# A change to a kernel

A Trainium2 kernel in raw Bass. Each change is traced through the code before it is run; then its result is given, and at the end why.

## The kernel

This version passes the check below. Parts that the changes do not touch are left out, as marked.

~~~python
import concourse.bass as bass
from concourse import mybir
from contextlib import ExitStack
def macaron_block_kernel(nc, x, ln_gamma, ln_beta, w_qkv, w_out, b_out, w_gate, w_up, w_down, out):
    fp32, fp32r, bf16, i32 = mybir.dt.float32, mybir.dt.float32r, mybir.dt.bfloat16, mybir.dt.int32
    ALU, ACT, AX = mybir.AluOpType, mybir.ActivationFunctionType, mybir.AxisListType
    P = 128
    BATCH, SEQ, D = x.shape
    assert D == P
    QT = SEQ // P
    INNER = w_out.shape[1]
    DH = 64
    HEADS = INNER // DH
    PAIRS = HEADS // 2
    HID = w_gate.shape[0]
    HJ = HID // P
    assert HJ == 3
    SCALE_INT8 = 1.0 / 127.0
    SM_SCALE = DH ** -0.5
    EPS = 1e-5
    MASKED = -3.0e38
    WJ = 3 * HJ
    NPREP = 13
    POFF = [0, P, 3 * P, 6 * P]
    PCOLS = 10 * P
    TOFF = [P, 5 * P, 8 * P, 10 * P]
    TCOLS = 11 * P
    TGROUPS = [(P, [(0, q) for q in range(4)]),
# ... lines 29 to 33 left out
    with ctx:
        def sb(name, shape, dt=fp32):
            return ctx.enter_context(nc.sbuf_tensor(name, shape, dt))
        def sem(name):
            return ctx.enter_context(nc.semaphore(name))
# ... lines 39 to 42 left out
        minus_half = sb("minus_half", [P, QT])
        gamma = sb("gamma", [P, 1])
        beta = sb("beta", [P, 1])
        bout = sb("bout", [P, 1])
# ... lines 47 to 58 left out
        xa_hi = sb("xa_hi", [P, BATCH * SEQ], fp32r)
        xa_lo = sb("xa_lo", [P, BATCH * SEQ], fp32r)
        KINDS = ("ffn", "attn")
        VAR_EPS = {"ffn": (1.0, EPS), "attn": (1.0 + EPS, EPS * EPS)}
# ... lines 63 to 68 left out
        xn = {k: sb(f"xn_{k}", [P, QT, D]) for k in KINDS}
        xT_hi = sb("xT_hi", [P, SEQ], fp32r)
# ... lines 71 to 73 left out
        h_hi = sb("h_hi", [P, HJ, SEQ], fp32r)
        h_lo = sb("h_lo", [P, HJ, SEQ], fp32r)
        yT = sb("yT", [P, SEQ])
        xa_f = sb("xa_f", [P, SEQ])
        m_st = sb("m_st", [P, 2, 2 * P], fp32r)
        xv = sb("xv", [P, 2, SEQ], fp32r)
        xq = [xT_hi, xT_lo]
# ... lines 81 to 90 left out
        pt_hi = [sb(f"pt_hi{h}", [P, TCOLS], fp32r) for h in range(2)]
        pt_lo = [sb(f"pt_lo{h}", [P, TCOLS], fp32r) for h in range(2)]
        bank = [ctx.enter_context(nc.psum_tensor(f"bank{i}", [P, SEQ], fp32)) for i in range(8)]
        b_xT, b_g, b_u, b_d, b_back, b_xa = bank[0], bank[1:3], bank[3:5], bank[5], bank[6], bank[7]
        b_s01, b_s2, b_s3 = bank[0], bank[1], bank[2]
        b_t = [bank[3], bank[4]]
        b_x = [bank[5], bank[6]]
        b_y = bank[7]
        SBANK = {3: (b_s3, lambda h: 0), 2: (b_s2, lambda h: 0), 1: (b_s01, lambda h: 2 * P), 0: (b_s01, lambda h: h * P)}
        S_ORDER = [(0, 3), (0, 2), (0, 0), (1, 3), (1, 2), (1, 1)]
        E_ORDER = [(0, 3), (0, 2), (0, 1), (0, 0), (1, 0), (1, 3), (1, 2), (1, 1)]
        NS, NE = len(S_ORDER), len(E_ORDER)
        def s_count(n, h, q):
            return NS * n + S_ORDER.index((0, 0) if (h, q) in ((0, 1), (1, 0)) else (h, q)) + 1
        def e_count(n, h, q):
            return NE * n + E_ORDER.index((h, q)) + 1
        s_ld_ffn, s_ld_x0, s_ld_x = sem("ld_ffn"), sem("ld_x0"), sem("ld_x")
        s_ld_attn, s_ld_vec = sem("ld_attn"), sem("ld_vectors")
        s_ident, s_mask, s_zero = sem("ident_ready"), sem("mask_ready"), sem("zeros_ready")
        s_wf = sem("ffn_w_scaled")
        s_pp, s_ph, s_pl = sem("prep_product"), sem("prep_hi"), sem("prep_lo")
# ... lines 112 to 115 left out
        s_xn = {k: sem(f"normed_{k}") for k in KINDS}
        s_nmr = {k: sem(f"minus_mean_rstd_{k}") for k in KINDS}
        s_xT, s_xh, s_xl = sem("xT_psum"), sem("xT_hi"), sem("xT_lo")
        s_gate, s_up, s_silu, s_h = sem("gate"), sem("up"), sem("silu"), sem("h")
        s_hh, s_hl, s_hl1 = sem("h_hi"), sem("h_lo_0_2"), sem("h_lo_1")
        s_dn, s_yT = sem("down"), sem("ffn_yT")
        s_bk, s_x1 = sem("ffn_back"), sem("ffn_added")
        s_xaT, s_xaf, s_xah, s_xal = sem("xa_psum"), sem("xa_f"), sem("xa_hi"), sem("xa_lo")
# ... lines 124 to 126 left out
        s_T, s_phi, s_plo, s_pv = sem("probsT"), sem("pt_hi"), sem("pt_lo"), sem("pv")
        s_y, s_yb, s_fin = sem("attn_yT"), sem("attn_back"), sem("attn_added")
# ... lines 129 to 134 left out
        def seq_slice(t, b):
            return t[:, bass.ds(b * SEQ, SEQ)]
        def tiles(b):
            return xres[:, bass.ds(b * QT, QT), :]
        def attention_loop(eng, pair):
            pair(0, 0, 0, tail=False)
            with eng.Fori(0, BATCH - 1) as b:
                with eng.Fori(0, PAIRS // 2 - 1) as j:
                    pair(1, b, b * PAIRS + 2 * j + 1)
                    pair(0, b, b * PAIRS + 2 * j + 2)
                pair(1, b, b * PAIRS + (PAIRS - 1))
                pair(0, b + 1, b * PAIRS + PAIRS, done=b)
            with eng.Fori(0, PAIRS // 2 - 1) as j:
                pair(1, BATCH - 1, 2 * j + (1 + (BATCH - 1) * PAIRS))
                pair(0, BATCH - 1, 2 * j + (2 + (BATCH - 1) * PAIRS))
            pair(1, BATCH - 1, BATCH * PAIRS - 1, nxt=False)
        def ffn_phase(step, eng, m0, tail_steps):
            attn = tail_steps is not None
            last = BATCH - 1
            step(0, m0, prev=False, prev2=False, attn=attn)
            if attn:
# ... lines 156 to 160 left out
            step(last, m0 + last, nxt=False, nxt2=False, prev2=attn, attn=attn)
            step(last + 1, m0 + last + 1, cur=False, nxt=False, nxt2=False, prev2=attn, attn=attn)
            if attn:
                tail_steps[0]()
                step(last + 2, m0 + last + 2, cur=False, nxt=False, nxt2=False, prev=False)
                tail_steps[1]()
        block = ctx.enter_context(nc.Block())
        @block.sync
        def _(sp):
            sp.dma_start(xres[:, 0:QT, :], x_v[:, 0:QT, :]).then_inc(s_ld_x0, 16)
            wi = wffn_i[:, :].rearrange("p (w d) -> p w d", d=P)
            sp.dma_start(wi[:, 0:HJ, :], w_gate.rearrange("(j p) d -> p j d", p=P)).then_inc(s_ld_ffn, 16)
            sp.dma_start(wffn_i[:, 2 * HID:3 * HID], w_down).then_inc(s_ld_ffn, 16)
            sp.dma_start(xres[:, QT:, :], x_v[:, QT:, :]).then_inc(s_ld_x, 16)
            sp.dma_start(wqkv_sb[:, :, :], w_qkv.rearrange("(r p) d -> p r d", p=P)).then_inc(s_ld_attn, 16)
            sp.dma_start(wo_sb[:, :], w_out).then_inc(s_ld_attn, 16)
            sp.wait_ge(s_pl, NPREP - 2)
            sp.wait_ge(s_xal, BATCH)
            def stage_m(j, n):
                if not isinstance(n, int):
                    sp.wait_ge(s_t, 2 * n)
                sp.dma_start(m_st[:, 0, :].bitcast(fp32), m_hi[:, bass.ds(j * 2 * P, 2 * P)].bitcast(fp32)).then_inc(s_mst, 16)
                sp.dma_start(m_st[:, 1, :].bitcast(fp32), m_lo[:, bass.ds(j * 2 * P, 2 * P)].bitcast(fp32)).then_inc(s_mst, 16)
            def stage_x(b):
                if not isinstance(b, int):
                    sp.wait_ge(s_u, 2 * PAIRS * b)
                sp.dma_start(xv[:, 0, :].bitcast(fp32), seq_slice(xa_hi, b).bitcast(fp32)).then_inc(s_xv, 16)
                sp.dma_start(xv[:, 1, :].bitcast(fp32), seq_slice(xa_lo, b).bitcast(fp32)).then_inc(s_xv, 16)
                if not isinstance(b, int):
                    sp.wait_ge(s_s, NS * PAIRS * b)
                sp.dma_start(xq[0][:, :].bitcast(fp32), seq_slice(xa_hi, b).bitcast(fp32)).then_inc(s_xq, 16)
                sp.dma_start(xq[1][:, :].bitcast(fp32), seq_slice(xa_lo, b).bitcast(fp32)).then_inc(s_xq, 16)
            stage_m(0, 0)
            stage_x(0)
            with sp.Fori(1, PAIRS) as j:
                stage_m(j, j)
            with sp.Fori(1, BATCH) as b:
                stage_m(0, b * PAIRS)
                stage_x(b)
                with sp.Fori(1, PAIRS) as j:
# ... lines 201 to 206 left out
        def _(pool):
# ... lines 208 to 224 left out
            def factors(k, i):
                pool.wait_ge(s_ve[k], i + 1)
                pool.tensor_tensor(rstd[k][:, :], vareps[k][:, :], minus_half[:, :], ALU.pow).then_inc(s_rs[k], 1)
                pool.wait_ge(s_rs[k], i + 1)
                pool.tensor_tensor(nmr[k][:, :], negmean[k][:, :], rstd[k][:, :], ALU.mult).then_inc(s_nmr[k], 1)
            def ffn_step(c, m, cur=True, nxt=True, nxt2=True, prev=True, prev2=True, attn=True):
                if nxt2:
                    pool.wait_ge(s_xn["ffn"], m + 2)
                    factors("ffn", m + 2)
                if cur:
                    pool.wait_ge(s_hh, HJ * m + 2)
                    pool.tensor_tensor(h_lo[:, 1, :], h_f[:, 1, :], h_hi[:, 1, :].bitcast(fp32),
                                       ALU.subtract).then_inc(s_hl1, 1)
                if prev and attn:
                    if prev2:
                        pool.wait_ge(s_xn["attn"], c - 1)
                    factors("attn", c - 1)
                if prev2:
                    pool.wait_ge(s_xah, c - 1)
                    pool.tensor_tensor(seq_slice(xa_lo, c - 2), xa_f[:, :], seq_slice(xa_hi, c - 2).bitcast(fp32),
                                       ALU.subtract).then_inc(s_xal, 1)
            def nothing():
                pass
            factors("ffn", 0)
            pool.wait_ge(s_xn["ffn"], 1)
            factors("ffn", 1)
            ffn_phase(ffn_step, pool, 0, (nothing, nothing))
            def normalise(n, h, q):
                cols = prob[h][:, POFF[q]:POFF[q] + P * (q + 1)]
                pool.wait_ge(s_rc, e_count(n, h, q))
                pool.sem_inc(s_held, 1)
                pool.tensor_scalar(cols, cols, rrec[:, h, q:q + 1], 1.0, ALU.mult, ALU.mult).then_inc(s_nrm, 1)
            with pool.Fori(0, BATCH * PAIRS) as n:
                for h, q in E_ORDER:
                    normalise(n, h, q)
            factors("ffn", BATCH)
            pool.wait_ge(s_xn["ffn"], BATCH + 1)
            factors("ffn", BATCH + 1)
            ffn_phase(ffn_step, pool, BATCH, None)
        @block.scalar
        def _(act):
# ... lines 266 to 274 left out
            def tile_of(chunk):
                return lambda t: xres[:, bass.ds(chunk * QT + t, 1), :].rearrange("p a d -> p (a d)")
            def norm(k, i, src):
                act.wait_ge(s_nmr[k], i + 1)
                for t in range(QT):
                    last = act.activation(xn[k][:, t, :], src(t), ACT.Identity, bias=nmr[k][:, t:t + 1],
                                          scale=rstd[k][:, t:t + 1])
                last.then_inc(s_xn[k], 1)
            def ffn_step(c, m, cur=True, nxt=True, nxt2=True, prev=True, prev2=True, attn=True):
                def hidden(j):
                    act.wait_ge(s_gate, HJ * m + (j + 1))
                    act.activation(silu_g[:, j % 2, :], b_g[j % 2][:, :], ACT.Silu).then_inc(s_silu, 1)
                def hidden_hi(j):
                    act.wait_ge(s_h, HJ * m + (j + 1))
                    act.activation(h_hi[:, j, :], h_f[:, j % 2, :], ACT.Copy).then_inc(s_hh, 1)
                if cur:
                    hidden(0)
                if prev:
                    act.wait_ge(s_dn, m)
                    act.activation(yT[:, :], b_d[:, :], ACT.Copy).then_inc(s_yT, 1)
                if cur:
                    hidden_hi(0)
                    hidden(1)
                if prev2:
                    if not isinstance(c, int) or c > 2:
                        act.wait_ge(s_xaT, c - 2)
                    norm("attn", c - 2, tile_of(c - 2))
                if cur:
                    hidden_hi(1)
                    hidden(2)
                if nxt:
                    act.wait_ge(s_xT, m + 2)
                    act.activation(xT_hi[:, :], b_xT[:, :], ACT.Copy).then_inc(s_xh, 1)
                if cur:
                    hidden_hi(2)
                if nxt2:
                    norm("ffn", m + 2, tile_of(c + 2))
                if prev2:
                    act.wait_ge(s_xaf, c - 1)
                    act.activation(seq_slice(xa_hi, c - 2), xa_f[:, :], ACT.Copy).then_inc(s_xah, 1)
            def prepare_m_wo():
                for i in range(4):
                    act.wait_ge(s_pp, i + 4)
                    act.activation(four_heads(m_hi, i), four(bank[i + 3]), ACT.Copy, scale=SM_SCALE).then_inc(s_ph, 1)
                for i in range(2):
                    act.wait_ge(s_pp, i + 8)
                    act.activation(woT[:, i * SEQ:(i + 1) * SEQ], bank[i][:, :], ACT.Copy).then_inc(s_ph, 1)
            def prepare_n():
                for i in range(4):
                    act.wait_ge(s_pp, i + 10)
                    act.activation(four_heads(n_hi, i), four(bank[i + 3]), ACT.Copy).then_inc(s_ph, 1)
            def first_input(m):
                norm("ffn", m, tile_of(0))
                act.wait_ge(s_xT, m + 1)
                act.activation(xT_hi[:, :], b_xT[:, :], ACT.Copy).then_inc(s_xh, 1)
                norm("ffn", m + 1, tile_of(1))
            first_input(0)
            ffn_phase(ffn_step, act, 0, (prepare_m_wo, prepare_n))
            def pt_split(h, k, groups):
                if groups[0] == 0 and (not isinstance(k, int) or k > 1):
                    act.wait_ge(s_pv, k - 1)
                for g in groups:
                    off, w = TGROUPS[g][0], P * len(TGROUPS[g][1])
                    act.wait_ge(s_T, 3 * k + (g + 1))
                    act.activation(pt_hi[h][:, off:off + w], b_t[g % 2][:, 0:w], ACT.Copy).then_inc(s_phi, 1)
            def softmax(h, n):
                for eh, q in (E_ORDER[0:5] if h == 0 else E_ORDER[5:8]):
                    if not isinstance(n, int) or n > 0:
                        if q == 3:
                            act.wait_ge(s_T, 6 * n - 3 + 3 * h)
                        if (eh, q) == (1, 0):
                            act.wait_ge(s_T, 6 * n - 2)
                    sbank, off = SBANK[q]
                    act.wait_ge(s_max, s_count(n, eh, q))
                    act.activation(prob[eh][:, POFF[q]:POFF[q] + P * (q + 1)],
                                   sbank[:, off(eh):off(eh) + P * (q + 1)],
                                   ACT.Exp, bias=negm[:, eh, q:q + 1], scale=1.0,
                                   accum_out=rsum[:, eh, q:q + 1]).then_inc(s_exp, 1)
            def attn_y(b):
                act.wait_ge(s_pv, HEADS * (b + 1))
                act.activation(yT[:, :], b_y[:, :], ACT.Identity, bias=bout[:, :], scale=1.0).then_inc(s_y, 1)
            def scores_side(m):
                for h in range(2):
                    act.wait_ge(s_t, 2 * m + (h + 1))
                    if not isinstance(m, int) or m > 0:
                        act.wait_ge(s_s, NS * m - (3 if h == 0 else 0))
                    act.activation(t_hi[:, :, h, :], four(b_x[h]), ACT.Copy).then_inc(s_xhi, 1)
            def values_hi(buf, n, i):
# ... lines 363 to 365 left out
            def pair(i, b, n, tail=True, done=None, nxt=True):
                if tail:
                    pt_split(1, 2 * n - 1, (2,))
                softmax(0, n)
                values_hi(i, n, 0)
                values_hi(i, n, 1)
                if done is not None:
                    attn_y(done)
                pt_split(0, 2 * n, (0, 1, 2))
                softmax(1, n)
                if nxt:
                    scores_side(n + 1)
                pt_split(1, 2 * n + 1, (0, 1))
            scores_side(0)
            attention_loop(act, pair)
            pt_split(1, BATCH * HEADS - 1, (2,))
            attn_y(BATCH - 1)
            first_input(BATCH)
            ffn_phase(ffn_step, act, BATCH, None)
        @block.vector
        def _(dve):
            def stats(k, i, src):
                dve.sem_inc(s_held, 1)
                for t in range(QT):
                    last = dve.bn_stats(bnst[k][:, t, :], src(t))
                last.then_inc(s_st[k], 1)
                dve.wait_ge(s_st[k], i + 1)
                dve.sem_inc(s_held, 1)
                for t in range(QT):
                    last = dve.bn_aggr(bnmv[k][:, t, :], bnst[k][:, t, :])
                last.then_inc(s_mv[k], 1)
                dve.wait_ge(s_mv[k], i + 1)
                dve.tensor_scalar(negmean[k][:, :], bnmv[k][:, :, 0], -1.0, None, ALU.mult)
                dve.tensor_scalar(vareps[k][:, :], bnmv[k][:, :, 1], *VAR_EPS[k], ALU.mult, ALU.add).then_inc(s_ve[k], 1)
            def tile_of(chunk):
                return lambda t: xres[:, bass.ds(chunk * QT + t, 1), :].rearrange("p a d -> p (a d)")
            def flat(chunk):
                return tiles(chunk).rearrange("p t d -> p (t d)")
            def input_lo(m):
                dve.wait_ge(s_xh, m + 1)
                dve.tensor_tensor(xT_lo[:, :], b_xT[:, :], xT_hi[:, :].bitcast(fp32), ALU.subtract).then_inc(s_xl, 1)
            def hidden(m, j):
                dve.wait_ge(s_silu, HJ * m + (j + 1))
                dve.wait_ge(s_up, HJ * m + (j + 1))
                if j == 0 and (not isinstance(m, int) or m > 0):
                    dve.wait_ge(s_hl, 2 * m)
                if j == 2:
                    dve.wait_ge(s_hl, 2 * m + 1)
                dve.tensor_tensor(h_f[:, j % 2, :], silu_g[:, j % 2, :], b_u[j % 2][:, :], ALU.mult).then_inc(s_h, 1)
            def hidden_lo(m, j):
                dve.wait_ge(s_hh, HJ * m + (j + 1))
                dve.tensor_tensor(h_lo[:, j, :], h_f[:, j % 2, :], h_hi[:, j, :].bitcast(fp32),
                                  ALU.subtract).then_inc(s_hl, 1)
            def ffn_step(c, m, cur=True, nxt=True, nxt2=True, prev=True, prev2=True, attn=True):
                if cur:
                    hidden(m, 0)
                if nxt2:
                    stats("ffn", m + 2, tile_of(c + 2))
                if cur:
                    hidden_lo(m, 0)
                    hidden(m, 1)
                if prev:
                    dve.wait_ge(s_bk, m)
                    dve.scalar_tensor_tensor(flat(c - 1), b_back[:, :], 0.5, flat(c - 1),
                                             ALU.mult, ALU.add).then_inc(s_x1, 1)
                if cur:
                    hidden(m, 2)
                if nxt:
                    input_lo(m + 1)
                if cur:
                    hidden_lo(m, 2)
                if prev2:
                    if not isinstance(c, int) or c > 2:
                        dve.wait_ge(s_xal, c - 2)
                    dve.wait_ge(s_xaT, c - 1)
                    dve.tensor_scalar(xa_f[:, :], b_xa[:, :], gamma[:, :], beta[:, :],
                                      ALU.mult, ALU.add).then_inc(s_xaf, 1)
                if prev and attn:
                    dve.wait_ge(s_x1, c)
                    stats("attn", c - 1, tile_of(c - 1))
            def prepare_m():
                for i in range(4):
                    dve.wait_ge(s_ph, i + 4)
                    dve.scalar_tensor_tensor(four_heads(m_lo, i), four(bank[i + 3]), SM_SCALE,
                                             four_heads(m_hi, i).bitcast(fp32), ALU.mult, ALU.subtract).then_inc(s_pl, 1)
            def prepare_n():
                for i in range(4):
                    dve.wait_ge(s_ph, i + 10)
                    dve.tensor_tensor(four_heads(n_lo, i), four(bank[i + 3]), four_heads(n_hi, i).bitcast(fp32),
                                      ALU.subtract).then_inc(s_pl, 1)
            dve.wait_ge(s_ld_x0, 16)
            stats("ffn", 0, tile_of(0))
            dve.wait_ge(s_ld_ffn, 48)
            dve.tensor_scalar(wffn_f[:, :], wffn_i[:, :], SCALE_INT8, None, ALU.mult).then_inc(s_wf, 1)
            for i in range(3):
                cols = slice(i * SEQ, min((i + 1) * SEQ, WJ * P))
                dve.wait_ge(s_ph, i + 1)
                dve.tensor_tensor(wffn_lo[:, cols], bank[i + 5][:, 0:cols.stop - cols.start],
                                  wffn_hi[:, cols].bitcast(fp32), ALU.subtract).then_inc(s_pl, 1)
            input_lo(0)
            dve.wait_ge(s_ld_x, 16)
            dve.wait_ge(s_ld_vec, 48)
            stats("ffn", 1, tile_of(1))
            ffn_phase(ffn_step, dve, 0, (prepare_m, prepare_n))
            def pt_split(h, k, groups):
                for g in groups:
                    off, w = TGROUPS[g][0], P * len(TGROUPS[g][1])
                    dve.wait_ge(s_phi, 3 * k + (g + 1))
                    dve.tensor_tensor(pt_lo[h][:, off:off + w], b_t[g % 2][:, 0:w],
                                      pt_hi[h][:, off:off + w].bitcast(fp32), ALU.subtract).then_inc(s_plo, 1)
# ... lines 476 to 483 left out
            def recip(n, h, q):
                dve.wait_ge(s_exp, e_count(n, h, q))
                dve.reciprocal(rrec[:, h, q:q + 1], rsum[:, h, q:q + 1]).then_inc(s_rc, 1)
            def values_lo(buf, n, i):
                rows = slice(2 * i, 2 * i + 2)
                dve.wait_ge(s_xhi, 4 * n + (i + 3))
                dve.tensor_tensor(u_lo[buf][:, rows, :, :].rearrange("p k h d -> p (k h d)"), b_x[i][:, :],
                                  u_hi[buf][:, rows, :, :].rearrange("p k h d -> p (k h d)").bitcast(fp32),
                                  ALU.subtract).then_inc(s_xlo, 1)
# ... lines 493 to 503 left out
                if h == 0:
                    recip(n, 0, 0)
                    recip(n, 1, 0)
            def attn_add(b):
                dve.wait_ge(s_yb, b + 1)
                dve.tensor_tensor(tiles(b).rearrange("p t d -> p (t d)"), b_t[1][:, :],
                                  tiles(b).rearrange("p t d -> p (t d)"), ALU.add).then_inc(s_fin, 1)
            def scores_side(m):
                for h in range(2):
                    dve.wait_ge(s_xhi, 4 * m + (h + 1))
                    dve.tensor_tensor(t_lo[:, :, h, :], four(b_x[h]), t_hi[:, :, h, :].bitcast(fp32),
                                      ALU.subtract).then_inc(s_xlo, 1)
            def pair(i, b, n, tail=True, done=None, nxt=True):
                softmax(0, n, tail)
                values_lo(i, n, 0)
                values_lo(i, n, 1)
                pt_split(0, 2 * n, (0, 1))
                softmax(1, n, True)
                if done is not None:
                    attn_add(done)
                if nxt:
                    scores_side(n + 1)
                pt_split(1, 2 * n + 1, (0, 1))
            scores_side(0)
            attention_loop(dve, pair)
            pt_split(1, BATCH * HEADS - 1, (2,))
            dve.wait_ge(s_fin, BATCH - 1)
            stats("ffn", BATCH, tile_of(0))
            attn_add(BATCH - 1)
            dve.wait_ge(s_fin, BATCH)
            input_lo(BATCH)
            stats("ffn", BATCH + 1, tile_of(1))
            ffn_phase(ffn_step, dve, BATCH, None)
        @block.tensor
        def _(pe):
# ... lines 539 to 549 left out
            def transpose4(dst, src):
                for t in range(QT):
                    last = pe.transpose(dst[:, t * P:(t + 1) * P], src(t), ident[:, :])
                return last
            def ffn_input(m):
                pe.wait_ge(s_xn["ffn"], m + 1)
                transpose4(b_xT, lambda t: xn["ffn"][:, t, :]).then_inc(s_xT, 1)
            def ffn_w(part, j):
                cols = slice((part * HJ + j) * P, (part * HJ + j + 1) * P)
                return wffn_hi[:, cols], wffn_lo[:, cols]
            def gate_up(m, j):
                if j == 0 and (not isinstance(m, int) or m > 0):
                    pe.wait_ge(s_h, HJ * m)
                if j == 2:
                    pe.wait_ge(s_h, HJ * m + 1)
                split_product(b_g[j % 2][:, :], ffn_w(0, j), (xT_hi[:, :], xT_lo[:, :])).then_inc(s_gate, 1)
                split_product(b_u[j % 2][:, :], ffn_w(1, j), (xT_hi[:, :], xT_lo[:, :])).then_inc(s_up, 1)
            def down(m, j):
                if j == 1:
                    pe.wait_ge(s_hl1, m + 1)
                else:
                    pe.wait_ge(s_hl, 2 * m + (1 if j == 0 else 2))
                last = split_product(b_d[:, :], ffn_w(2, j), (h_hi[:, j, :], h_lo[:, j, :]),
                                     start=j == 0, stop=j == HJ - 1)
                if j == HJ - 1:
                    last.then_inc(s_dn, 1)
            def ffn_step(c, m, cur=True, nxt=True, nxt2=True, prev=True, prev2=True, attn=True):
                if cur:
                    pe.wait_ge(s_xl, m + 1)
                    gate_up(m, 0)
                if prev:
                    down(m - 1, 2)
                if cur:
                    gate_up(m, 1)
                if prev:
                    pe.wait_ge(s_yT, m)
                    transpose4(b_back, lambda t: yT[:, t * P:(t + 1) * P]).then_inc(s_bk, 1)
                if cur:
                    gate_up(m, 2)
                if nxt:
                    ffn_input(m + 1)
                if cur:
                    down(m, 0)
                if prev2:
                    pe.wait_ge(s_xn["attn"], c - 1)
                    if not isinstance(c, int) or c > 2:
                        pe.wait_ge(s_xaf, c - 2)
                    transpose4(b_xa, lambda t: xn["attn"][:, t, :]).then_inc(s_xaT, 1)
                if cur:
                    down(m, 1)
            def head_rows(part, head):
# ... lines 601 to 603 left out
            def prepare_m_wo():
                pe.wait_ge(s_x1, BATCH)
                pe.wait_ge(s_ld_attn, 32)
                for i in range(4):
                    for k, head in enumerate(heads_of(i)):
                        last = pe.matmul(bank[i + 3][:, k * P:(k + 1) * P], head_rows(1, head), head_rows(0, head),
                                         start=True, stop=True)
                    last.then_inc(s_pp, 1)
                for i in range(2):
                    for k in range(4):
                        last = pe.transpose(bank[i][:, k * P:(k + 1) * P],
                                            wo_sb[:, (4 * i + k) * P:(4 * i + k + 1) * P], ident[:, :])
                    last.then_inc(s_pp, 1)
            def prepare_n():
                pe.wait_ge(s_ph, 9)
                for i in range(4):
                    pe.wait_ge(s_pl, i + 4)
                    for k, head in enumerate(heads_of(i)):
                        half = slice(DH * (head % 2), DH * (head % 2) + DH)
                        last = pe.matmul(bank[i + 3][:, k * P:(k + 1) * P], head_rows(2, head),
                                         woT[half, (head // 2) * P:(head // 2 + 1) * P], start=True, stop=True)
                    last.then_inc(s_pp, 1)
            ffn_input(0)
            pe.wait_ge(s_pl, 3)
            ffn_phase(ffn_step, pe, 0, (prepare_m_wo, prepare_n))
            pe.wait_ge(s_xal, BATCH)
            pe.wait_ge(s_pl, NPREP - 2)
            pe.wait_ge(s_mask, 3)
            pe.wait_ge(s_zero, 6)
            def transpose_probs(h, k, groups, done=None):
                for g in groups:
                    if g == 0:
# ... lines 636 to 696 left out
                        last = split_product(b_x[i][:, (kt % 2) * 2 * P:(kt % 2 + 1) * 2 * P],
                                             (xv[:, 0, rows], xv[:, 1, rows]), (n_hi[:, cols], n_lo[:, cols]))
                    last.then_inc(s_u, 1)
            def attn_back():
                transpose4(b_t[1], lambda t: yT[:, t * P:(t + 1) * P]).then_inc(s_yb, 1)
            def scores_side(b, m):
                pe.wait_ge(s_mst, 32 * (m + 1))
                for h in range(2):
                    if not isinstance(m, int) or m > 0:
                        pe.wait_ge(s_xlo, 4 * m - 1 + h)
                    cols = slice(h * P, (h + 1) * P)
                    split_product(b_x[h][:, :], (m_st[:, 0, cols], m_st[:, 1, cols]),
                                  (seq_slice(xa_hi, b), seq_slice(xa_lo, b))).then_inc(s_t, 1)
            def pair(i, b, n, tail=True, done=None, nxt=True):
# ... lines 711 to 720 left out
                scores(1, b, n, (1,))
                if done is not None:
                    pe.wait_ge(s_plo, 6 * n + 2)
                    pe.wait_ge(s_y, done + 1)
                    attn_back()
                if nxt:
                    scores_side((n + 1) // PAIRS, n + 1)
                probs_values(0, 2 * n, i, n, first=done is not None or not tail, done=done)
                transpose_probs(1, 2 * n + 1, (0, 1), done)
            scores_side(0, 0)
            attention_loop(pe, pair)
            k = BATCH * HEADS - 1
            transpose_probs(1, k, (2,))
            probs_values(1, k, 1, BATCH * PAIRS - 1, last_of_seq=True)
            ffn_input(BATCH)
            pe.wait_ge(s_y, BATCH)
            attn_back()
            ffn_phase(ffn_step, pe, BATCH, None)
_INS = ['L0_attn_x', 'L0_attn_ln_gamma', 'L0_attn_ln_beta', 'L0_attn_w_qkv', 'L0_attn_w_out', 'L0_attn_b_out',
        'L0_ffn_w_gate', 'L0_ffn_w_up', 'L0_ffn_w_down']
def kernel(**inputs):
# ... lines 742 to 747 left out
    for name in _INS:
        a = _np.ascontiguousarray(inputs[name])
        arrays[f"in_{name}_dram"] = a
        args.append(nc.dram_tensor(f"in_{name}_dram", a.shape, _mybir.dt.from_np(a.dtype), kind="ExternalInput").ap())
    shape = arrays["in_L0_attn_x_dram"].shape
    args.append(nc.dram_tensor("out_0_dram", shape, _mybir.dt.float32, kind="ExternalOutput").ap())
# ... lines 754 to 757 left out
~~~

## The check

Each version is built for the chip and then run in the instruction-level simulator with its race detector on. The run must end, and the outputs must be finite and agree with the reference within bounds. A version can fail by a data race, a semaphore race, a deadlock, NaN or inf, wrong values, a read of memory that it has not written, or a refusal by the build. The simulator fills memory that was never written with NaN and refuses most reads of bytes that still belong to an earlier tile. The race detector takes semaphore waits and drains, with what follows from them, as order. Queue order serves between TensorE's matmuls and transposes, except in the row-tile case below; on another engine it does not order a compute instruction's write after an earlier compute instruction's read, whatever the distance. It also counts as data races, when nothing orders them, two engines on one PSUM bank and 32-partition quadrant, reads included; two matmuls from different row tiles of one tiling mode into one bank and quadrant; and two Pool instructions in which different Q7 cores both read or both write the same 16 partitions, the cores being counted from each operand's start partition. A wait on an engine's compute instruction covers its earlier compute instructions. Most reads of SBUF or PSUM bytes last written under another tensor's name are refused, padding included.

## Change 1, to the kernel above

~~~diff
--- before.py
+++ after.py
@@ -74,6 +74,7 @@
         h_hi = sb("h_hi", [P, HJ, SEQ], fp32r)
         h_lo = sb("h_lo", [P, HJ, SEQ], fp32r)
         yT = sb("yT", [P, SEQ])
+        table = sb("table", [P, 1])
         xa_f = sb("xa_f", [P, SEQ])
         m_st = sb("m_st", [P, 2, 2 * P], fp32r)
         xv = sb("xv", [P, 2, SEQ], fp32r)
@@ -91,7 +92,7 @@
         pt_hi = [sb(f"pt_hi{h}", [P, TCOLS], fp32r) for h in range(2)]
         pt_lo = [sb(f"pt_lo{h}", [P, TCOLS], fp32r) for h in range(2)]
         bank = [ctx.enter_context(nc.psum_tensor(f"bank{i}", [P, SEQ], fp32)) for i in range(8)]
-        b_xT, b_g, b_u, b_d, b_back, b_xa = bank[0], bank[1:3], bank[3:5], bank[5], bank[6], bank[7]
+        b_xT, b_g, b_d, b_back, b_u, b_xa = bank[0], bank[1:3], bank[3], bank[4], bank[5:7], bank[7]
         b_s01, b_s2, b_s3 = bank[0], bank[1], bank[2]
         b_t = [bank[3], bank[4]]
         b_x = [bank[5], bank[6]]
@@ -148,8 +149,8 @@
                 pair(1, BATCH - 1, 2 * j + (1 + (BATCH - 1) * PAIRS))
                 pair(0, BATCH - 1, 2 * j + (2 + (BATCH - 1) * PAIRS))
             pair(1, BATCH - 1, BATCH * PAIRS - 1, nxt=False)
-        def ffn_phase(step, eng, m0, tail_steps):
-            attn = tail_steps is not None
+        def ffn_phase(step, eng, m0, prepare):
+            attn = prepare is not None
             last = BATCH - 1
             step(0, m0, prev=False, prev2=False, attn=attn)
             if attn:
@@ -161,9 +162,7 @@
             step(last, m0 + last, nxt=False, nxt2=False, prev2=attn, attn=attn)
             step(last + 1, m0 + last + 1, cur=False, nxt=False, nxt2=False, prev2=attn, attn=attn)
             if attn:
-                tail_steps[0]()
-                step(last + 2, m0 + last + 2, cur=False, nxt=False, nxt2=False, prev=False)
-                tail_steps[1]()
+                prepare()
         block = ctx.enter_context(nc.Block())
         @block.sync
         def _(sp):
@@ -174,26 +173,31 @@
             sp.dma_start(xres[:, QT:, :], x_v[:, QT:, :]).then_inc(s_ld_x, 16)
             sp.dma_start(wqkv_sb[:, :, :], w_qkv.rearrange("(r p) d -> p r d", p=P)).then_inc(s_ld_attn, 16)
             sp.dma_start(wo_sb[:, :], w_out).then_inc(s_ld_attn, 16)
-            sp.wait_ge(s_pl, NPREP - 2)
-            sp.wait_ge(s_xal, BATCH)
             def stage_m(j, n):
                 if not isinstance(n, int):
                     sp.wait_ge(s_t, 2 * n)
+                else:
+                    sp.wait_ge(s_pl, 7)
                 sp.dma_start(m_st[:, 0, :].bitcast(fp32), m_hi[:, bass.ds(j * 2 * P, 2 * P)].bitcast(fp32)).then_inc(s_mst, 16)
                 sp.dma_start(m_st[:, 1, :].bitcast(fp32), m_lo[:, bass.ds(j * 2 * P, 2 * P)].bitcast(fp32)).then_inc(s_mst, 16)
             def stage_x(b):
                 if not isinstance(b, int):
                     sp.wait_ge(s_u, 2 * PAIRS * b)
+                else:
+                    sp.wait_ge(s_xal, 1)
                 sp.dma_start(xv[:, 0, :].bitcast(fp32), seq_slice(xa_hi, b).bitcast(fp32)).then_inc(s_xv, 16)
                 sp.dma_start(xv[:, 1, :].bitcast(fp32), seq_slice(xa_lo, b).bitcast(fp32)).then_inc(s_xv, 16)
                 if not isinstance(b, int):
                     sp.wait_ge(s_s, NS * PAIRS * b)
+                else:
+                    sp.wait_ge(s_up, HJ * BATCH)
                 sp.dma_start(xq[0][:, :].bitcast(fp32), seq_slice(xa_hi, b).bitcast(fp32)).then_inc(s_xq, 16)
                 sp.dma_start(xq[1][:, :].bitcast(fp32), seq_slice(xa_lo, b).bitcast(fp32)).then_inc(s_xq, 16)
             stage_m(0, 0)
             stage_x(0)
             with sp.Fori(1, PAIRS) as j:
                 stage_m(j, j)
+            sp.wait_ge(s_xal, BATCH)
             with sp.Fori(1, BATCH) as b:
                 stage_m(0, b * PAIRS)
                 stage_x(b)
@@ -227,11 +231,15 @@
                 pool.tensor_tensor(rstd[k][:, :], vareps[k][:, :], minus_half[:, :], ALU.pow).then_inc(s_rs[k], 1)
                 pool.wait_ge(s_rs[k], i + 1)
                 pool.tensor_tensor(nmr[k][:, :], negmean[k][:, :], rstd[k][:, :], ALU.mult).then_inc(s_nmr[k], 1)
+            def attn_lo(i):
+                pool.wait_ge(s_xah, i + 1)
+                pool.tensor_tensor(seq_slice(xa_lo, i), xa_f[:, :], seq_slice(xa_hi, i).bitcast(fp32),
+                                   ALU.subtract).then_inc(s_xal, 1)
             def ffn_step(c, m, cur=True, nxt=True, nxt2=True, prev=True, prev2=True, attn=True):
                 if nxt2:
                     pool.wait_ge(s_xn["ffn"], m + 2)
                     factors("ffn", m + 2)
-                if cur:
+                if cur and attn:
                     pool.wait_ge(s_hh, HJ * m + 2)
                     pool.tensor_tensor(h_lo[:, 1, :], h_f[:, 1, :], h_hi[:, 1, :].bitcast(fp32),
                                        ALU.subtract).then_inc(s_hl1, 1)
@@ -240,24 +248,24 @@
                         pool.wait_ge(s_xn["attn"], c - 1)
                     factors("attn", c - 1)
                 if prev2:
-                    pool.wait_ge(s_xah, c - 1)
-                    pool.tensor_tensor(seq_slice(xa_lo, c - 2), xa_f[:, :], seq_slice(xa_hi, c - 2).bitcast(fp32),
-                                       ALU.subtract).then_inc(s_xal, 1)
-            def nothing():
-                pass
+                    attn_lo(c - 2)
             factors("ffn", 0)
             pool.wait_ge(s_xn["ffn"], 1)
             factors("ffn", 1)
-            ffn_phase(ffn_step, pool, 0, (nothing, nothing))
+            ffn_phase(ffn_step, pool, 0, lambda: attn_lo(BATCH - 1))
             def normalise(n, h, q):
                 cols = prob[h][:, POFF[q]:POFF[q] + P * (q + 1)]
                 pool.wait_ge(s_rc, e_count(n, h, q))
                 pool.sem_inc(s_held, 1)
                 pool.tensor_scalar(cols, cols, rrec[:, h, q:q + 1], 1.0, ALU.mult, ALU.mult).then_inc(s_nrm, 1)
-            with pool.Fori(0, BATCH * PAIRS) as n:
+            with pool.Fori(0, BATCH * PAIRS - 1) as n:
                 for h, q in E_ORDER:
                     normalise(n, h, q)
+            for h, q in E_ORDER[0:5]:
+                normalise(BATCH * PAIRS - 1, h, q)
             factors("ffn", BATCH)
+            for h, q in E_ORDER[5:]:
+                normalise(BATCH * PAIRS - 1, h, q)
             pool.wait_ge(s_xn["ffn"], BATCH + 1)
             factors("ffn", BATCH + 1)
             ffn_phase(ffn_step, pool, BATCH, None)
@@ -280,7 +288,23 @@
                     last = act.activation(xn[k][:, t, :], src(t), ACT.Identity, bias=nmr[k][:, t:t + 1],
                                           scale=rstd[k][:, t:t + 1])
                 last.then_inc(s_xn[k], 1)
+            def input_hi(m):
+                act.wait_ge(s_xT, m + 1)
+                act.activation(xT_hi[:, :], b_xT[:, :], ACT.Copy).then_inc(s_xh, 1)
+            def attn_norm(i):
+                if not isinstance(i, int) or i > 0:
+                    act.wait_ge(s_xaT, i)
+                norm("attn", i, tile_of(i))
+            def attn_hi(i):
+                act.wait_ge(s_xaf, i + 1)
+                act.activation(seq_slice(xa_hi, i), xa_f[:, :], ACT.Copy).then_inc(s_xah, 1)
+            def attn_y(b):
+                act.wait_ge(s_pv, HEADS * (b + 1))
+                act.activation(yT[:, :], b_y[:, :], ACT.Identity, bias=bout[:, :], scale=1.0).then_inc(s_y, 1)
+            def load_table(func):
+                act.activation(table[:, :], minus_half[:, 0:1], func)
             def ffn_step(c, m, cur=True, nxt=True, nxt2=True, prev=True, prev2=True, attn=True):
+                last_phase_begins = isinstance(m, int) and m == BATCH and not attn
                 def hidden(j):
                     act.wait_ge(s_gate, HJ * m + (j + 1))
                     act.activation(silu_g[:, j % 2, :], b_g[j % 2][:, :], ACT.Silu).then_inc(s_silu, 1)
@@ -289,29 +313,29 @@
                     act.activation(h_hi[:, j, :], h_f[:, j % 2, :], ACT.Copy).then_inc(s_hh, 1)
                 if cur:
                     hidden(0)
+                if last_phase_begins:
+                    attn_y(BATCH - 1)
                 if prev:
                     act.wait_ge(s_dn, m)
                     act.activation(yT[:, :], b_d[:, :], ACT.Copy).then_inc(s_yT, 1)
                 if cur:
                     hidden_hi(0)
                     hidden(1)
+                if last_phase_begins:
+                    norm("ffn", BATCH + 1, tile_of(1))
                 if prev2:
-                    if not isinstance(c, int) or c > 2:
-                        act.wait_ge(s_xaT, c - 2)
-                    norm("attn", c - 2, tile_of(c - 2))
+                    attn_norm(c - 2)
                 if cur:
                     hidden_hi(1)
                     hidden(2)
                 if nxt:
-                    act.wait_ge(s_xT, m + 2)
-                    act.activation(xT_hi[:, :], b_xT[:, :], ACT.Copy).then_inc(s_xh, 1)
+                    input_hi(m + 1)
                 if cur:
                     hidden_hi(2)
                 if nxt2:
                     norm("ffn", m + 2, tile_of(c + 2))
                 if prev2:
-                    act.wait_ge(s_xaf, c - 1)
-                    act.activation(seq_slice(xa_hi, c - 2), xa_f[:, :], ACT.Copy).then_inc(s_xah, 1)
+                    attn_hi(c - 2)
             def prepare_m_wo():
                 for i in range(4):
                     act.wait_ge(s_pp, i + 4)
@@ -323,13 +347,18 @@
                 for i in range(4):
                     act.wait_ge(s_pp, i + 10)
                     act.activation(four_heads(n_hi, i), four(bank[i + 3]), ACT.Copy).then_inc(s_ph, 1)
-            def first_input(m):
-                norm("ffn", m, tile_of(0))
-                act.wait_ge(s_xT, m + 1)
-                act.activation(xT_hi[:, :], b_xT[:, :], ACT.Copy).then_inc(s_xh, 1)
-                norm("ffn", m + 1, tile_of(1))
-            first_input(0)
-            ffn_phase(ffn_step, act, 0, (prepare_m_wo, prepare_n))
+            def prepare():
+                prepare_m_wo()
+                attn_norm(BATCH - 1)
+                load_table(ACT.Exp)
+                prepare_n()
+                attn_hi(BATCH - 1)
+            norm("ffn", 0, tile_of(0))
+            act.wait_ge(s_zero, 6)
+            load_table(ACT.Silu)
+            input_hi(0)
+            norm("ffn", 1, tile_of(1))
+            ffn_phase(ffn_step, act, 0, prepare)
             def pt_split(h, k, groups):
                 if groups[0] == 0 and (not isinstance(k, int) or k > 1):
                     act.wait_ge(s_pv, k - 1)
@@ -350,9 +379,6 @@
                                    sbank[:, off(eh):off(eh) + P * (q + 1)],
                                    ACT.Exp, bias=negm[:, eh, q:q + 1], scale=1.0,
                                    accum_out=rsum[:, eh, q:q + 1]).then_inc(s_exp, 1)
-            def attn_y(b):
-                act.wait_ge(s_pv, HEADS * (b + 1))
-                act.activation(yT[:, :], b_y[:, :], ACT.Identity, bias=bout[:, :], scale=1.0).then_inc(s_y, 1)
             def scores_side(m):
                 for h in range(2):
                     act.wait_ge(s_t, 2 * m + (h + 1))
@@ -375,28 +401,38 @@
                 softmax(1, n)
                 if nxt:
                     scores_side(n + 1)
+                else:
+                    norm("ffn", BATCH, tile_of(0))
+                    load_table(ACT.Silu)
                 pt_split(1, 2 * n + 1, (0, 1))
             scores_side(0)
             attention_loop(act, pair)
+            input_hi(BATCH)
             pt_split(1, BATCH * HEADS - 1, (2,))
-            attn_y(BATCH - 1)
-            first_input(BATCH)
             ffn_phase(ffn_step, act, BATCH, None)
         @block.vector
         def _(dve):
-            def stats(k, i, src):
+            def stats_tiles(k, src):
                 dve.sem_inc(s_held, 1)
                 for t in range(QT):
                     last = dve.bn_stats(bnst[k][:, t, :], src(t))
                 last.then_inc(s_st[k], 1)
+            def stats_merge(k, i):
                 dve.wait_ge(s_st[k], i + 1)
                 dve.sem_inc(s_held, 1)
                 for t in range(QT):
                     last = dve.bn_aggr(bnmv[k][:, t, :], bnst[k][:, t, :])
                 last.then_inc(s_mv[k], 1)
+            def stats_end(k, i):
+                if not isinstance(i, int) or i > 0:
+                    dve.wait_ge(s_nmr[k], i)
                 dve.wait_ge(s_mv[k], i + 1)
                 dve.tensor_scalar(negmean[k][:, :], bnmv[k][:, :, 0], -1.0, None, ALU.mult)
                 dve.tensor_scalar(vareps[k][:, :], bnmv[k][:, :, 1], *VAR_EPS[k], ALU.mult, ALU.add).then_inc(s_ve[k], 1)
+            def stats(k, i, src):
+                stats_tiles(k, src)
+                stats_merge(k, i)
+                stats_end(k, i)
             def tile_of(chunk):
                 return lambda t: xres[:, bass.ds(chunk * QT + t, 1), :].rearrange("p a d -> p (a d)")
             def flat(chunk):
@@ -415,34 +451,53 @@
             def hidden_lo(m, j):
                 dve.wait_ge(s_hh, HJ * m + (j + 1))
                 dve.tensor_tensor(h_lo[:, j, :], h_f[:, j % 2, :], h_hi[:, j, :].bitcast(fp32),
-                                  ALU.subtract).then_inc(s_hl, 1)
+                                  ALU.subtract).then_inc(s_hl1 if j == 1 else s_hl, 1)
+            def attn_add(b):
+                dve.wait_ge(s_yb, b + 1)
+                dve.tensor_tensor(flat(b), b_t[1][:, :], flat(b), ALU.add).then_inc(s_fin, 1)
+            def attn_input(i):
+                if not isinstance(i, int) or i > 0:
+                    dve.wait_ge(s_xal, i)
+                dve.wait_ge(s_xaT, i + 1)
+                dve.tensor_scalar(xa_f[:, :], b_xa[:, :], gamma[:, :], beta[:, :],
+                                  ALU.mult, ALU.add).then_inc(s_xaf, 1)
             def ffn_step(c, m, cur=True, nxt=True, nxt2=True, prev=True, prev2=True, attn=True):
+                last_phase_begins = isinstance(m, int) and m == BATCH and not attn
                 if cur:
                     hidden(m, 0)
                 if nxt2:
-                    stats("ffn", m + 2, tile_of(c + 2))
+                    stats_tiles("ffn", tile_of(c + 2))
                 if cur:
                     hidden_lo(m, 0)
+                if nxt2:
+                    stats_merge("ffn", m + 2)
+                if cur:
                     hidden(m, 1)
+                if nxt2:
+                    stats_end("ffn", m + 2)
+                if last_phase_begins:
+                    attn_add(BATCH - 1)
                 if prev:
                     dve.wait_ge(s_bk, m)
                     dve.scalar_tensor_tensor(flat(c - 1), b_back[:, :], 0.5, flat(c - 1),
                                              ALU.mult, ALU.add).then_inc(s_x1, 1)
+                if prev and attn:
+                    dve.wait_ge(s_x1, c)
+                    stats_tiles("attn", tile_of(c - 1))
+                if cur and not attn:
+                    hidden_lo(m, 1)
                 if cur:
                     hidden(m, 2)
                 if nxt:
                     input_lo(m + 1)
+                if prev and attn:
+                    stats_merge("attn", c - 1)
                 if cur:
                     hidden_lo(m, 2)
+                if prev and attn:
+                    stats_end("attn", c - 1)
                 if prev2:
-                    if not isinstance(c, int) or c > 2:
-                        dve.wait_ge(s_xal, c - 2)
-                    dve.wait_ge(s_xaT, c - 1)
-                    dve.tensor_scalar(xa_f[:, :], b_xa[:, :], gamma[:, :], beta[:, :],
-                                      ALU.mult, ALU.add).then_inc(s_xaf, 1)
-                if prev and attn:
-                    dve.wait_ge(s_x1, c)
-                    stats("attn", c - 1, tile_of(c - 1))
+                    attn_input(c - 2)
             def prepare_m():
                 for i in range(4):
                     dve.wait_ge(s_ph, i + 4)
@@ -466,7 +521,11 @@
             dve.wait_ge(s_ld_x, 16)
             dve.wait_ge(s_ld_vec, 48)
             stats("ffn", 1, tile_of(1))
-            ffn_phase(ffn_step, dve, 0, (prepare_m, prepare_n))
+            def prepare():
+                prepare_m()
+                prepare_n()
+                attn_input(BATCH - 1)
+            ffn_phase(ffn_step, dve, 0, prepare)
             def pt_split(h, k, groups):
                 for g in groups:
                     off, w = TGROUPS[g][0], P * len(TGROUPS[g][1])
@@ -504,10 +563,6 @@
                 if h == 0:
                     recip(n, 0, 0)
                     recip(n, 1, 0)
-            def attn_add(b):
-                dve.wait_ge(s_yb, b + 1)
-                dve.tensor_tensor(tiles(b).rearrange("p t d -> p (t d)"), b_t[1][:, :],
-                                  tiles(b).rearrange("p t d -> p (t d)"), ALU.add).then_inc(s_fin, 1)
             def scores_side(m):
                 for h in range(2):
                     dve.wait_ge(s_xhi, 4 * m + (h + 1))
@@ -515,6 +570,9 @@
                                       ALU.subtract).then_inc(s_xlo, 1)
             def pair(i, b, n, tail=True, done=None, nxt=True):
                 softmax(0, n, tail)
+                if not nxt:
+                    dve.wait_ge(s_fin, BATCH - 1)
+                    stats("ffn", BATCH, tile_of(0))
                 values_lo(i, n, 0)
                 values_lo(i, n, 1)
                 pt_split(0, 2 * n, (0, 1))
@@ -526,12 +584,8 @@
                 pt_split(1, 2 * n + 1, (0, 1))
             scores_side(0)
             attention_loop(dve, pair)
+            input_lo(BATCH)
             pt_split(1, BATCH * HEADS - 1, (2,))
-            dve.wait_ge(s_fin, BATCH - 1)
-            stats("ffn", BATCH, tile_of(0))
-            attn_add(BATCH - 1)
-            dve.wait_ge(s_fin, BATCH)
-            input_lo(BATCH)
             stats("ffn", BATCH + 1, tile_of(1))
             ffn_phase(ffn_step, dve, BATCH, None)
         @block.tensor
@@ -558,6 +612,8 @@
                 cols = slice((part * HJ + j) * P, (part * HJ + j + 1) * P)
                 return wffn_hi[:, cols], wffn_lo[:, cols]
             def gate_up(m, j):
+                if j == 0:
+                    pe.wait_ge(s_xl, m + 1)
                 if j == 0 and (not isinstance(m, int) or m > 0):
                     pe.wait_ge(s_h, HJ * m)
                 if j == 2:
@@ -573,16 +629,28 @@
                                      start=j == 0, stop=j == HJ - 1)
                 if j == HJ - 1:
                     last.then_inc(s_dn, 1)
+            def attn_back(b):
+                pe.wait_ge(s_y, b + 1)
+                transpose4(b_t[1], lambda t: yT[:, t * P:(t + 1) * P]).then_inc(s_yb, 1)
+            def attn_input(i):
+                pe.wait_ge(s_xn["attn"], i + 1)
+                if not isinstance(i, int) or i > 0:
+                    pe.wait_ge(s_xaf, i)
+                transpose4(b_xa, lambda t: xn["attn"][:, t, :]).then_inc(s_xaT, 1)
             def ffn_step(c, m, cur=True, nxt=True, nxt2=True, prev=True, prev2=True, attn=True):
-                if cur:
-                    pe.wait_ge(s_xl, m + 1)
+                last_phase_begins = isinstance(m, int) and m == BATCH and not attn
+                if cur and not last_phase_begins:
                     gate_up(m, 0)
                 if prev:
                     down(m - 1, 2)
                 if cur:
                     gate_up(m, 1)
+                if last_phase_begins:
+                    attn_back(BATCH - 1)
                 if prev:
                     pe.wait_ge(s_yT, m)
+                    if isinstance(m, int) and m == BATCH + 1:
+                        pe.wait_ge(s_fin, BATCH)
                     transpose4(b_back, lambda t: yT[:, t * P:(t + 1) * P]).then_inc(s_bk, 1)
                 if cur:
                     gate_up(m, 2)
@@ -591,10 +659,7 @@
                 if cur:
                     down(m, 0)
                 if prev2:
-                    pe.wait_ge(s_xn["attn"], c - 1)
-                    if not isinstance(c, int) or c > 2:
-                        pe.wait_ge(s_xaf, c - 2)
-                    transpose4(b_xa, lambda t: xn["attn"][:, t, :]).then_inc(s_xaT, 1)
+                    attn_input(c - 2)
                 if cur:
                     down(m, 1)
             def head_rows(part, head):
@@ -625,8 +690,11 @@
                     last.then_inc(s_pp, 1)
             ffn_input(0)
             pe.wait_ge(s_pl, 3)
-            ffn_phase(ffn_step, pe, 0, (prepare_m_wo, prepare_n))
-            pe.wait_ge(s_xal, BATCH)
+            def prepare():
+                prepare_m_wo()
+                prepare_n()
+                attn_input(BATCH - 1)
+            ffn_phase(ffn_step, pe, 0, prepare)
             pe.wait_ge(s_pl, NPREP - 2)
             pe.wait_ge(s_mask, 3)
             pe.wait_ge(s_zero, 6)
@@ -697,9 +765,8 @@
                         last = split_product(b_x[i][:, (kt % 2) * 2 * P:(kt % 2 + 1) * 2 * P],
                                              (xv[:, 0, rows], xv[:, 1, rows]), (n_hi[:, cols], n_lo[:, cols]))
                     last.then_inc(s_u, 1)
-            def attn_back():
-                transpose4(b_t[1], lambda t: yT[:, t * P:(t + 1) * P]).then_inc(s_yb, 1)
             def scores_side(b, m):
+                pe.wait_ge(s_xal, b + 1)
                 pe.wait_ge(s_mst, 32 * (m + 1))
                 for h in range(2):
                     if not isinstance(m, int) or m > 0:
@@ -721,20 +788,18 @@
                 scores(1, b, n, (1,))
                 if done is not None:
                     pe.wait_ge(s_plo, 6 * n + 2)
-                    pe.wait_ge(s_y, done + 1)
-                    attn_back()
+                    attn_back(done)
                 if nxt:
                     scores_side((n + 1) // PAIRS, n + 1)
                 probs_values(0, 2 * n, i, n, first=done is not None or not tail, done=done)
                 transpose_probs(1, 2 * n + 1, (0, 1), done)
             scores_side(0, 0)
             attention_loop(pe, pair)
+            ffn_input(BATCH)
             k = BATCH * HEADS - 1
             transpose_probs(1, k, (2,))
+            gate_up(BATCH, 0)
             probs_values(1, k, 1, BATCH * PAIRS - 1, last_of_seq=True)
-            ffn_input(BATCH)
-            pe.wait_ge(s_y, BATCH)
-            attn_back()
             ffn_phase(ffn_step, pe, BATCH, None)
 _INS = ['L0_attn_x', 'L0_attn_ln_gamma', 'L0_attn_ln_beta', 'L0_attn_w_qkv', 'L0_attn_w_out', 'L0_attn_b_out',
         'L0_ffn_w_gate', 'L0_ffn_w_up', 'L0_ffn_w_down']
~~~

### Trace

1. The hunks, in order.
- `table` [P,1] is added.
- FFN banks move: `b_d`=3, `b_back`=4, `b_u`=5,6. `b_g`, `b_xT` and `b_xa` stay.
- `ffn_phase` takes one `prepare`; step last+2 is gone.
- SP replaces its two leading waits by `s_pl` 7, `s_xal` 1, `s_up` HJ*BATCH and a later `s_xal` BATCH.
- Pool gets `attn_lo`, does `h_lo[:,1]` only in phase 1, and places `factors("ffn", BATCH)` inside the last pair's normalises.
- ACT adds table loads and moves `attn_y(BATCH-1)`, `norm` BATCH and `norm` BATCH+1.
- DVE splits `stats`, adds an `s_nmr` wait, does `hidden_lo(m,1)` in phase 2 on `s_hl1`, and moves `input_lo(BATCH)` and the last `attn_add`.
- PE moves `ffn_input(BATCH)`, `gate_up(BATCH,0)` and the last `attn_back`; `s_xal` is now waited in `scores_side`.

2. `table`: is its source `minus_half[:, 0:1]` written first? ACT's `norm("ffn", 0)` waits `s_nmr` 1. That follows Pool's `pow`, which reads `minus_half`, so the fill is ordered before the first load whatever `s_zero` counts. The increments of `s_zero` are in lines not printed; PE already waits for 6. Nothing reads `table`, and the operands are legal SBUF fp32. It grows SBUF by four bytes of data per partition.

3. New banks in phase 1. The startup split uses banks 5..7, and PE waits `s_pl` 3 before `gate_up(0,0)`, so banks 5,6 are free for `b_u`. `prepare_m_wo` writes banks 3..6 and 0,1 after `s_x1` BATCH. That DVE increment covers the earlier DVE reads of `b_u`, `b_back` and `b_xT`; ACT's silu and `yT` reads precede it through `s_silu`, `s_yT` and `s_bk`. `prepare_n` waits `s_ph` 9 and `s_pl` i+4, so each of banks 3..6 has been read by both engines.

4. SP. `s_pl` reaches 3 from the FFN weights and 7 after `prepare_m`, so `m_hi` and `m_lo` are complete at 7. `stage_x(0)` reads slice 0 after `s_xal` 1. Does its write into `xq`, which is `xT_hi/xT_lo`, hit live FFN input? The last PE read of them is `gate_up(last,2)`, whose final matmul brings `s_up` to 3*BATCH; earlier ACT and DVE uses precede it. Slices from 1 on are staged after `s_xal` BATCH.

5. PE no longer waits `s_xal` BATCH before attention. `scores_side(0,0)` writes banks 5,6 after `s_pl` 11 = 3+4+4, the end of `prepare_n`. It reads slice b after `s_xal` b+1. Bank 7 is the question: `b_y` could meet DVE's last read of `b_xa`. DVE issues `attn_input(BATCH-1)` before its `scores_side(0)`, and ACT's `attn_y` comes later. The waits inside `scores` and `probs_values` are not printed. However, printed `scores_side(m)` for m=1 waits `s_xlo` 3, beyond anything before that DVE read, and the scores product needs `t_lo` from the same DVE stream.

6. DVE stats, WAR by WAR.
- `bnst`: `stats_end` i waits `s_mv` i+1 before the next `bn_stats`, covering the `bn_aggr` reads.
- `bnmv`: `stats_merge` i+1 waits `s_st` i+2, raised by a `bn_stats` issued after the `tensor_scalar` reads, so those are covered.
- `negmean`, `vareps`: `dve.wait_ge(s_nmr[k], i)` covers Pool's reads.

Can that wait cycle? At step c, attn waits `s_nmr` c-1, from Pool's step c-1, which needs `stats_end` c-2 and ACT's norm c-3. All are from earlier steps.

7. End of phase 1. Step last+1 runs `attn_input(last-1)` and attn stats of last. ACT's `prepare` then runs `attn_norm(last)` after `s_xaT` last. PE's `attn_input(last)` waits `s_xn` BATCH and `s_xaf` last. DVE overwrites `xa_f` after `s_xal` last. ACT's `attn_hi` and Pool's `attn_lo` follow. ACT reaches `prepare_n` needing only `s_pp`, and PE reaches it needing `s_ph` 9, met before `attn_norm`. No cycle.

8. Last pair. DVE runs `softmax(0)` (recips of the first five E_ORDER entries), then `stats("ffn", BATCH)`. Pool normalises five, runs `factors`, then the other three. ACT norms after `softmax(1)`. None waits on a later item of another. Chunk 0 is complete by `s_fin` BATCH-1.

9. `ffn_input(BATCH)` overwrites bank 0, which held scores. It waits `s_xn` BATCH+1, raised by ACT after all its exps; each exp followed its `s_max`. Then `input_hi(BATCH)` overwrites `xT_hi` after `s_xT`, a PE increment later than every scores read.

10. `gate_up(BATCH,0)` writes banks 1 and 5 before the last PV. It waits `s_xl` BATCH+1, which DVE raises after `values_lo`, both softmaxes and `pt_split(...,(0,1))`. The PV accumulator is bank 7, so the start flags in banks 1 and 5 do not clear its bits; the Trainium skill's PSUM page confines the clearing to the bank and the written quadrants.

11. First step of phase 2, m=BATCH. PE: `gate_up(m,1)` into banks 2,6, then `attn_back` after `s_y` BATCH. ACT: `hidden(0)`, `attn_y`, `hidden_hi(0)`, `hidden(1)`, `norm` BATCH+1. DVE: `hidden(m,1)`, `stats_end` waiting `s_nmr` BATCH+2, then `attn_add` after `s_yb` BATCH. Pool supplies that `s_nmr` from `stats` BATCH+1, done before the phase. Every edge points to something already issued.

12. Bank 3: `down(BATCH,0)` replaces `b_t[0]`, after `s_hl` 2m+1, later in DVE than the last `pt_split`. Bank 4 is both `b_t[1]` and `b_back`. The `s_fin` wait is emitted only if step BATCH+1 is static, and lines 156..160 are not printed. It holds either way: before writing `b_back`, PE ran `down(BATCH,2)` after `s_hl` 2*BATCH+2, raised after `attn_add`.

13. `s_hl1` now has two incrementers. Pool makes BATCH increments in phase 1, and PE consumes `s_hl1` BATCH before attention starts; DVE's first comes long after, so no wait can be met by either. `h_f[:,1]` is rewritten in `hidden(m+1,1)` after `s_up`, and that PE product follows `down(m,1)`, which waited `s_hl1` m+1.

14. Chunk data: `stats` BATCH+1 and BATCH+2 read chunks 1 and 2 before `attn_add(BATCH-1)`. That is right for BATCH of 4 or more. BATCH is not printed, which leaves a small doubt. For later stats of chunk BATCH-1, DVE's own waits in the next step cover the add.

15. Forecast: no fault was found and a pass is expected. The riskiest new access is `gate_up(BATCH, 0)` into the score and value banks ahead of the last PV. `pe.wait_ge(s_xl, m + 1)` closes it. The remaining doubt lies in the batch size and the unprinted waits.

Verdict before the run: it passes the check (chance of passing: 84 in 100).

### Result

The version passed the check.

## Why change 1 passed

A near version failed with a data race:

~~~text
RaceCondition: Single-core race (core 0)
WRITE(negmean_attn) without proper synchronization with prior op READ(negmean_attn) which is Pool instruction #59, but this WRITE is only synchronized with Pool instructions through #57.
Prior Instruction I-286 :  PL TensorTensor wait:S[rstd_attn]>=7 out=[dt.float32@nmr_attn_set:[[4, 128], [1, 4]]] in=[dt.float32@negmean_attn_set:[[4, 128], [1, 4]], dt.float32@rstd_attn_set:[[4, 128], [1, 4]]] op=AluOpType.mult  update:S[minus_mean_rstd_attn]++1
[cut]
~~~

From that version to this one:

~~~diff
--- before.py
+++ after.py
@@ -425,4 +425,6 @@
                 last.then_inc(s_mv[k], 1)
             def stats_end(k, i):
+                if not isinstance(i, int) or i > 0:
+                    dve.wait_ge(s_nmr[k], i)
                 dve.wait_ge(s_mv[k], i + 1)
                 dve.tensor_scalar(negmean[k][:, :], bnmv[k][:, :, 0], -1.0, None, ALU.mult)
~~~

The riskiest move is in DVE's `ffn_step`: `stats_end("attn", c - 1)` now runs before `attn_input(c - 2)`. It overwrites `negmean` and `vareps`, which Pool's `factors("attn", c - 2)` reads.

In the passing kernel before the change, `dve.wait_ge(s_xaT, c - 1)` stood ahead of the attention stats. PE raised that count after `s_xn["attn"]` c-1, and ACT raised that one after `s_nmr["attn"]` c-1. So Pool's reads were ordered through the chain. The reordering takes that wait out from in front of the write.

`dve.wait_ge(s_nmr[k], i)` restores the order directly. Without it, the near version failed on `WRITE(negmean_attn)` against Pool's multiply. That multiply waits `S[rstd_attn]>=7`, which is `factors("attn", 6)`, and raises `minus_mean_rstd_attn` to 7. The next write is likely `stats_end("attn", 7)`, whose added wait asks for exactly 7.

The wait cannot close a cycle: Pool reaches that count in step c-1, from stats and an ACT norm of earlier steps.

The deciding rule comes from the check and the message: a write after another engine's read needs a semaphore path to that read. Here the path reached only Pool instruction #57, not #59. The simulator pass does not settle behaviour on a chip.

The trace in hindsight. The forecast was right. Step 6 decided it: it names `negmean` and `vareps`, Pool's reads and the `s_nmr` wait, and tests that wait for a cycle. It does not say that the old `s_xaT` chain had been lost, and the last step ranked `gate_up(BATCH, 0)` as riskier.

No step's conclusion is false. One clause of step 7 is wrong as written: ACT does not reach `prepare_n` needing only `s_pp`, because `attn_norm(BATCH - 1)` stands before it and waits `s_xaT` BATCH-1 and `s_nmr["attn"]` BATCH. PE and Pool raise both counts in step last+1, before PE's `prepare_n`, so there is still no cycle.

Step 14's doubt is likely closed: the message's `S[rstd_attn]>=7` followed by another write implies at least 8 chunks if the near run used the same shapes, above the 4 required. Steps 5, 8, 9 and 10 rest partly on left-out lines of `scores`, `softmax` and `probs_values`. The pass shows no fault there on the tested shape; other shapes are not run.

To carry over. When a producer's overwrite of a single buffer is moved earlier in a pipelined step, list the waits it now precedes and check whether one of them carried, through other engines, the order after the last reader. If so, and no wait left in front of it carries that order, the order must be restored, for instance by a direct wait on that reader's semaphore, with its count checked for a cycle.
